# A change to a kernel

A Trainium2 kernel in raw Bass. Each change is traced through the code before it is run; then its result is given, and at the end why.

## The inputs

The reference program's inputs, by name, type and shape:

~~~text
L0_attn_x: float32 [8, 512, 128]
L0_attn_alpha: float32 []
L0_attn_Wq: float32 [128, 128]
L0_attn_bq: float32 [128]
L0_attn_Wk: float32 [128, 128]
L0_attn_bk: float32 [128]
L0_attn_Wv: float32 [128, 128]
L0_attn_bv: float32 [128]
L0_attn_W_o: float32 [16, 8, 8]
L0_attn_Wfc: float32 [128, 128]
L0_attn_bfc: float32 [128]
L0_ffn_router_w: float32 [8, 128]
L0_ffn_expert_bias: float32 [8]
L0_ffn_w1: float32 [8, 256, 128]
L0_ffn_w3: float32 [8, 256, 128]
L0_ffn_w2: float32 [8, 128, 256]
L0_ffn_sw1: float32 [2, 256, 128]
L0_ffn_sw3: float32 [2, 256, 128]
L0_ffn_sw2: float32 [2, 128, 256]
L1_attn_Wq: float32 [128, 128]
L1_attn_Wk: float32 [128, 128]
L1_attn_Wv: float32 [128, 128]
L1_attn_Wo: float32 [128, 128]
L1_ffn_w_g: float32 [8, 128]
L1_ffn_c_fc: float32 [8, 128, 512]
L1_ffn_c_proj: float32 [8, 512, 128]
~~~

## The kernel

This version passes the check below. Parts that the changes do not touch are left out, as marked.

~~~python
from contextlib import ExitStack
import concourse.bass as bass
from concourse import mybir
ALU = mybir.AluOpType
ACT = mybir.ActivationFunctionType
AX = mybir.AxisListType
F32 = mybir.dt.float32
F32R = mybir.dt.float32r
BF16 = mybir.dt.bfloat16
I32 = mybir.dt.int32
P = 128
B, S, D = 8, 512, 128
TOK = B * S
TPC = S // P
TILES = TOK // P
H, HD = 16, 8
# ... lines 17 to 24 left out
WIN = 2 * P
HALO = 64
# ... lines 27 to 29 left out
def macaron(nc, x, alpha, w_qkv0, bias_rows0, wo0, wo0_t, wfc0, router0, expert_bias, up0, down0,
            w_qkv1, wo1, router1, up1, down1, out, stop_after=99):
    ctx = ExitStack()
    with ctx:
# ... lines 34 to 37 left out
        ps = ctx.enter_context(nc.psum_tensor("ps", [P, 8, 512], F32))
        X = sb("X", [P, TILES, D])
        XT = sb("XT", [P, TOK])
        dn1 = sb("dn1", [P, U1, HB1, D])
        ident = sb("ident", [P, P])
        ident_b = sb("ident_b", [P, P], BF16)
        before = sb("before", [P, P], BF16)
# ... lines 45 to 58 left out
        xn = sb("xn", [P, TPC, D])
        xT_c = sb("xT_c", [P, S])
        alpha_s = sb("alpha_s", [P, 1])
        col = sb("col", [P, 24])
        load = {k: sem(f"load_{k}") for k in ("x", "up0", "up1", "rest", "small", "dn1")}
# ... lines 64 to 73 left out
        for n in names:
            kinds = ["tr_done", "xt_copied", "lg_done", "lg_copied", "var_ready", "rstd_ready", "xn_ready"]
            if n == "F1b":
                kinds = []
            if n in ("P", "F0a", "F1a"):
                kinds = [k for k in kinds if k != "lg_copied" and (k != "lg_done" or n == "P")]
            if n == "P":
                kinds.append("split_done")
            if n[0] == "F":
                kinds += ["split_done", "up_done", "pre_done", "hi_done", "lo_done", "down_done", "y_copied", "y_back", "x_added"]
                kinds += ["prod_done", "weighed"] if n[1] == "0" else ["sq_done", "lo_pool"]
# ... lines 85 to 91 stand in the diff
                          "t_ready", "y_exp", "pvh_done"]
            sems[n] = {k: sem(f"{n}_{k}") for k in kinds}
        ENGINES = 4
        LAG, RING, SLOTS = (4, 5), (5, 8), (4, 8)
# ... lines 96 to 103 left out
        def norm_stats_vector(eng, s, i, c):
# ... lines 105 to 111 left out
            eng.tensor_scalar(var_eps[:, :], mv[:, :, 1], EPS, None, ALU.add).then_inc(s["var_ready"], 1)
# ... lines 113 to 119 left out
        def norm_logits_vector(eng, s, i, c, lay, bank=7):
            eng.wait_ge(s["lg_done"], i + 1)
            lg = ps[:, bank, 0:TPC * E].rearrange("p (t e) -> p t e", e=E)
            dst = logits[:, bass.ds(TPC * c, TPC), :]
            eng.tensor_tensor(dst, lg, ebias[:, lay, :].unsqueeze(1).to_broadcast([P, TPC, E]),
                              ALU.add).then_inc(s["lg_copied"], 1)
# ... lines 126 to 128 left out
        def norm_turn_tensor(eng, s, i, bank=6):
# ... lines 130 to 134 left out
        def norm_logits_tensor(eng, s, i, lay, bank=7):
# ... lines 136 to 141 left out
        def norm_scalar(eng, s, i, c, lay, bank=6):
            eng.wait_ge(s["tr_done"], i + 2)
            if lay is not None:
                eng.wait_ge(s["lg_copied"], i + 1)
            eng.activation(xT_c[:, :], ps[:, bank, :], ACT.Copy).then_inc(s["xt_copied"], 1)
            eng.activation(XT[:, bass.ds(c * S, S)], ps[:, bank, :], ACT.Copy).then_inc(s["xt_copied"], 1)
# ... lines 148 to 179 left out
        def split_gpsimd(eng, s, XS, c, p):
            hi, lo = XS[:, p, 0, :], XS[:, p, 1, :]
# ... lines 182 to 184 left out
            eng.tensor_tensor(lo, xt, hi.bitcast(F32), ALU.subtract).then_inc(s["split_done"], 1)
        def ffn_tensor(eng, s, lay, XS, hl, yT, w_hi, w_lo, dn_hi, dn_lo, nxt):
            U, HB, G = ffn_shape(lay)
# ... lines 188 to 191 left out
            def up(c, p, done, j):
# ... lines 193 to 198 left out
                for g in range(G):
                    bank = (j * G + g) % 4
# ... lines 201 to 205 left out
            def down(c, p, done, j):
# ... lines 207 to 216 left out
                y, hi, lo = ps[:, 4 + p, :], hl[:, 0, j % slots, :], hl[:, 1, j % slots, :]
# ... lines 218 to 220 left out
            def turn_back(c, p):
# ... lines 222 to 249 left out
        def gated_scalar(eng, s, h, hl, yT, nxt):
            U, HB, G = ffn_shape(0)
# ... lines 252 to 286 left out
        def squared_scalar(eng, s, h, hl, yT, nxt):
            U, HB, G = ffn_shape(1)
# ... lines 289 to 324 left out
        def gated_vector(eng, s, h, hl, nxt):
            U, HB, G = ffn_shape(0)
# ... lines 327 to 350 left out
        def squared_vector(eng, s, h, hl, cwb, loads, nxt):
            U, HB, G = ffn_shape(1)
# ... lines 353 to 386 left out
        def gated_gpsimd(eng, s, XS, h, cwb, loads, nxt):
            U, HB, G = ffn_shape(0)
# ... lines 389 to 405 left out
        def squared_gpsimd(eng, s, XS, h, hl, nxt):
            U, HB, G = ffn_shape(1)
# ... lines 408 to 429 left out
        def gate_gpsimd(eng):
            eng.tensor_tensor(gated[:, :], half_neg[:, 0:1], half_neg[:, 0:1], ALU.mult)
            eng.drain()
# ... lines 433 to 550 left out
        OUT = 7
# ... lines 552 to 557 left out
        def tail_steps(s, lay, rows_of, on, oT, rden, bank=OUT):
            def turn_out_tensor(eng, n, t):
                eng.wait_ge(s["ot_copied"], TPC * n)
                eng.wait_ge(s["on_ready"], TPC * n + t)
                for g in range(4):
                    last = eng.transpose(ps[:, bank, g * P:(g + 1) * P], rows_of(t, g), ident[:, :])
                last.then_inc(s["on_tr"], 1)
            def divide_vector(eng, n, t):
                eng.wait_ge(s["on_tr"], TPC * n + t + 1)
                v = ps[:, bank, :].rearrange("p (h r) -> p h r", r=32)
                eng.reciprocal(rden, v[:, :, HD])
                eng.drain()
                eng.tensor_tensor(on[:, t, :].rearrange("p (h d) -> p h d", d=HD), v[:, :, 0:HD],
                                  rden.unsqueeze(2).to_broadcast([P, H, HD]), ALU.mult).then_inc(s["on_ready"], 1)
            def turn_back_tensor(eng, n):
                eng.wait_ge(s["on_ready"], TPC * (n + 1))
                for t in range(TPC):
                    last = eng.transpose(ps[:, bank, t * P:(t + 1) * P], on[:, t, :], ident[:, :])
                last.then_inc(s["oT_tr"], 1)
            def copy_back_scalar(eng, n):
                eng.wait_ge(s["oT_tr"], n)
                eng.activation(oT[:, :], ps[:, bank, :], ACT.Copy).then_inc(s["oT_ready"], 1)
            def project_out_tensor(eng, n):
                eng.wait_ge(s["oT_ready"], n)
                for t in range(TPC):
                    last = eng.matmul(ps[:, bank, t * P:(t + 1) * P], oT[:, t * P:(t + 1) * P], out_w[lay][:, :],
                                      start=True, stop=True)
                last.then_inc(s["o_done"], 1)
            def residual_vector(eng, n, chunk):
                eng.wait_ge(s["o_done"], n)
                x_c = tiles_of(chunk)
                eng.tensor_tensor(x_c, x_c, ps[:, bank, :].rearrange("p (t d) -> p t d", d=D),
                                  ALU.add).then_inc(s["x_added"], 1)
            return (turn_out_tensor, divide_vector, turn_back_tensor, copy_back_scalar, project_out_tensor,
                    residual_vector)
        r0 = ExitStack()
        bq_s, bk, bv, bfc = (sb(n, [P, D], F32, r0) for n in ("bq_s", "bk", "bv", "bfc"))
# ... lines 595 to 599 left out
        with ExitStack() as st:
# ... lines 601 to 609 left out
            def body(block):
                s = sems["P"]
                @block.sync
                def _(eng):
# ... lines 614 to 627 left out
                def _(eng):
# ... lines 629 to 652 left out
                def _(eng):
# ... lines 654 to 673 left out
                def _(eng):
# ... lines 675 to 684 left out
                def _(eng):
# ... lines 686 to 702 left out
                    eng.wait_ge(load["small"], 16 * (12 + H))
# ... lines 704 to 715 left out
        def ffn_phase(name, lay, nxt):
# ... lines 717 to 720 left out
            U, HB, G = ffn_shape(lay)
            number = ["F0a", "F0b", "F1a", "F1b"].index(name)
# ... lines 723 to 725 left out
            with ExitStack() as st:
                XS = sb(f"{name}_xs", [P, 2, 2, S], F32R, st)
# ... lines 728 to 742 left out
                def body(block):
# ... lines 744 to 746 left out
                    def _(eng):
                        if lay == 1:
                            eng.wait_ge(bar, ENGINES * b0)
                            eng.dma_start(w_raw, up1).then_inc(load["up1"], 16)
                            eng.dma_start(dn1[:, :, :, :], down1).then_inc(load["dn1"], 16)
                        weights_sync(eng, s, lay, cw_t, cwb, m0 + 3, number)
                    @block.tensor
                    def _(eng):
# ... lines 755 to 758 left out
                        eng.wait_ge(dn_split, number + 1)
# ... lines 760 to 762 left out
                    def _(eng):
                        if lay == 1:
                            eng.wait_ge(load["up1"], 16 * load_number)
                            eng.activation(w_top, w_raw, ACT.Copy).then_inc(up1_top, 1)
                            eng.wait_ge(load["dn1"], 16 * load_number)
                        eng.activation(dn_hi[:, :, :, :], dn_raw[:, :, :, :], ACT.Copy).then_inc(dn_top, 1)
# ... lines 769 to 776 left out
                    def _(eng):
# ... lines 778 to 784 left out
                    def _(eng):
# ... lines 786 to 789 left out
                        eng.wait_ge(dn_top, number + 1)
# ... lines 791 to 798 left out
        def window(t):
            lo, hi = max(0, t * P - HALO), min(S, t * P - HALO + WIN)
            return lo, hi, lo - (t * P - HALO), hi - (t * P - HALO)
        def attn0():
# ... lines 803 to 811 stand in the diff
            state["bar"] += 1
            state["step"] += 5
            with ExitStack() as st:
                def ab(n, shape, dt=F32):
# ... lines 816 to 851 stand in the diff
                    @block.gpsimd
                    def _(eng):
# ... lines 854 to 862 stand in the diff
                            return a[:, :, :, k * HD:(k + 1) * HD].rearrange("p t h r -> p (t h) r")
                        def rows_q(k, p):
                            q3 = qs[:, 0].rearrange("p t (h d) -> p (t h) d", d=HD)
# ... lines 866 to 872 left out
                        def rows_k(k):
                            k3 = qs[:, 1].rearrange("p t (h d) -> p (t h) d", d=HD)
                            gate_gpsimd(eng)
                            eng.tensor_copy(three(KA, 0), k3)
                            eng.tensor_copy(three(KA, 2), k3)
# ... lines 878 to 908 stand in the diff
                        barrier(eng, b0)
                    @block.scalar
                    def _(eng):
# ... lines 912 to 914 left out
                        eng.wait_ge(step, n0 + 3)
                        eng.activation(col[:, 22:23], ps[:, 0, 0:1], ACT.Exp, scale=-1.0).then_inc(step, 1)
                        def input_scalar(chunk):
# ... lines 918 to 956 stand in the diff
                                    take_turned(number, KT[:, (g + 1) % 4, :])
                                if n % 4 == 1:
                                    take_turned(number, QT[:, (g + 1) % 2, :])
                                if n % 4 == 2:
                                    if first and g == 0:
# ... lines 962 to 993 stand in the diff
                    @block.vector
                    def _(eng):
                        norm_credits_vector(eng, s, nxt)
# ... lines 997 to 1009 left out
                        eng.tensor_tensor(col[:, 18:19], col[:, 20:21], col[:, 8:9], ALU.mult)
                        eng.tensor_scalar(col[:, 21:22], col[:, 16:17], col[:, 19:20], 1.0 / (B * D), ALU.mult, ALU.mult)
                        eng.drain()
# ... lines 1013 to 1018 stand in the diff
                        eng.scalar_tensor_tensor(out=dist[:, 1, :], in0=dist[:, 0, :], scalar=-1.0, in1=dist[:, 0, :],
                                                 op0=ALU.mult, op1=ALU.max)
                        eng.drain()
# ... lines 1022 to 1034 left out
                        def take_q(k):
                            eng.wait_ge(s["pj_done"], 3 * k + 1)
                            if not (isinstance(k, int) and k == 0):
                                eng.wait_ge(s["asm_done"], 2 * k - 1)
                            eng.scalar_tensor_tensor(out=qs[:, 0],
# ... lines 1040 to 1042 left out
                                                     op0=ALU.mult, op1=ALU.add).then_inc(s["qs_ready"], 1)
                        def take_k(k):
                            eng.wait_ge(s["pj_done"], 3 * k + 2)
                            if not (isinstance(k, int) and k == 0):
                                eng.wait_ge(s["asm_done"], 2 * k)
# ... lines 1048 to 1067 stand in the diff
                            for n in range(UNITS):
                                maxima(c, p, n)
                                if n == 0:
# ... lines 1071 to 1086 stand in the diff
                        norm_apply_vector(eng, s, B, B - 2)
# ... lines 1088 to 1094 stand in the diff
                        norm_logits_vector(eng, s, B + 1, B - 1, nxt, SPARE)
                        barrier(eng, b0)
                    @block.tensor
                    def _(eng):
                        norm_credits_tensor(eng, s)
                        eng.sem_inc(s["on_tr"], TPC)
                        eng.wait_ge(step, n0 + 2)
                        eng.matmul(ps[:, 0, 0:1], ones_f[:, :], col[:, 20:21], start=True, stop=True).then_inc(step, 1)
                        def project(part):
                            for t in range(TPC):
                                last = eng.matmul(ps[:, SPARE, t * P:(t + 1) * P], xa[:, t * P:(t + 1) * P],
                                                  qkv_w[lay][:, part * D:(part + 1) * D], start=True, stop=True)
                            last.then_inc(s["pj_done"], 1)
                        def turn(number, src, g):
                            eng.wait_ge(s["taken"], number)
                            for t in range(TPC):
                                last = eng.transpose(
                                    ps[:, TURN, t * P:(t + 1) * P],
                                    src[:, t, 4 * g:4 * g + 4, :].rearrange("p h r -> p (h r)").bitcast(F32),
# ... lines 1114 to 1180 stand in the diff
                                    if first and g == 0:
# ... lines 1182 to 1193 stand in the diff
                                        eng.wait_ge(s["asm_done"], 2 * (c + 2))
                                    turn(number, KA, (g + 1) % 4)
                                if n % 4 == 1:
                                    turn(number, QA[:, p if g < 3 else 1 - p], (g + 1) % 4)
                                if n % 4 == 2:
                                    if g > 0:
                                        eng.wait_ge(s["m_ready"], c * HALVES + 8 * g)
                                        turn(number, QA[:, p], g - 1)
                                    elif not first:
                                        eng.wait_ge(s["m_ready"], c * HALVES)
                                        turn(number, QA[:, 1 - p], 3)
                                    else:
                                        eng.wait_ge(s["taken"], number)
                                        eng.sem_inc(s["qk_tr"], 1)
                                u = n - BEHIND
                                if u >= 0:
# ... lines 1210 to 1255 stand in the diff
                            turn_out(eng, B, t)
                        turn_back(eng, B)
                        project_out(eng, B)
# ... lines 1259 to 1263 left out
        def attn1():
# ... lines 1265 to 1268 left out
            GR = H // 2
            UR, YR = 4, 6
            SETS = H // 4
            PAIRS = H // 2
# ... lines 1273 to 1276 left out
            VC = 16
            with ExitStack() as st:
                def ab(n, shape, dt=F32):
                    return sb(f"{name}_{n}", shape, dt, st)
                oT = ab("oT", [P, S])
                xa = ab("xa", [P, S])
                rden = ab("rden", [P, H])
                VA = ab("VA", [P, (TPC * H + 1) * VC])
                QT = ab("QT", [P, GR, S], F32R)
                KT = ab("KT", [P, GR, S], F32R)
                OT = ab("OT", [P, SETS, S])
                Um = ab("U", [P, UR, TPC, S])
                Y = ab("Y", [P, YR - 2, TPC, S])
# ... lines 1290 to 1293 left out
                TURN = 3
# ... lines 1295 to 1299 left out
                def y_two(m, h):
                    n = y_number(m, h)
                    two = Y[:, n:n + 2] if n < YR - 2 else y_more[:, 0:2]
# ... lines 1303 to 1307 left out
                QA = up1_hi[:, :, :].rearrange("p u n -> p (u n)").rearrange("p (h r) -> p h r", r=64)
                KA = up1_lo[:, :, :].rearrange("p u n -> p (u n)").rearrange("p (h r) -> p h r", r=64)
                on = xn
# ... lines 1311 to 1328 left out
                def load_rows_gpsimd(eng, c):
                    eng.wait_ge(s["k_done"], c + 1)
                    gate(eng)
                    eng.tensor_copy(xa[:, :], XT[:, bass.ds(((c + 1) % B) * S, S)]).then_inc(s["xa_ready"], 1)
                def load_values_gpsimd(eng, c, first):
# ... lines 1334 to 1336 left out
                    eng.tensor_copy(xT_c[:, :], XT[:, bass.ds(c * S, S)]).then_inc(s["xv_ready"], 1)
# ... lines 1338 to 1350 left out
                def take_k_vector(eng, k, bank):
# ... lines 1352 to 1358 left out
                    eng.scalar_tensor_tensor(out=KA[:, :, 8:16], in0=k3, scalar=-2.0, in1=KA[:, :, 0:8].bitcast(F32),
                                             op0=ALU.mult, op1=ALU.subtract).then_inc(s["k_taken"], 1)
# ... lines 1361 to 1419 left out
                    eng.tensor_copy((QT, KT)[i % 2][:, i // 2, :], ps[:, bank, :]).then_inc(s["turned"], 1)
# ... lines 1421 to 1469 left out
                    eng.tensor_copy(OT[:, g, :], ps[:, OUT, :]).then_inc(s["ot_copied"], 1)
                def body(block):
                    @block.gpsimd
                    def _(eng):
# ... lines 1474 to 1483 left out
                        def add(c, m, h):
# ... lines 1485 to 1631 left out
                        eng.sem_inc(s["on_tr"], TPC)
                        eng.sem_inc(s["pvh_done"], 1)
                        def outputs(c, m, pair, kts):
                            if kts[0] == 0:
                                eng.wait_ge(s["y_exp"], c * H + 2 * pair + 2)
                                if pair == 0:
                                    eng.wait_ge(s["v_taken"], c + 1)
                                if pair % 2 == 0:
                                    eng.wait_ge(s["ot_copied"], c * SETS + pair // 2)
                            for kt in kts:
                                for h in (2 * pair, 2 * pair + 1):
                                    j = 32 * (h % 4)
                                    v0 = (kt * H + h) * VC
                                    last = eng.matmul(ps[j:j + 32, OUT, :], VA[:, v0:v0 + 32], y_slot(m, h)[:, kt, :],
                                                      start=(kt == 0), stop=(kt == TPC - 1))
                            if kts[-1] == TPC - 1:
                                last.then_inc(s["pvh_done"], 1)
# ... lines 1649 to 1808 left out
    w1 = np.concatenate([a["L0_ffn_sw1"], a["L0_ffn_w1"]], 0)
# ... lines 1810 to 1839 left out
~~~

## The check

Each version is built for the chip and then run in the instruction-level simulator with its race detector on. The run must end, and the outputs must be finite and agree with the reference within bounds. A version can fail by a data race, a semaphore race, a deadlock, NaN or inf, wrong values, a read of memory that it has not written, or a refusal by the build. The simulator fills memory that was never written with NaN and refuses most reads of bytes that still belong to an earlier tile.

## Change 1, to the kernel above

~~~diff
--- before.py
+++ after.py
@@ -85,7 +85,7 @@
             if n[0] == "A":
                 kinds += ["asm_done", "qk_tr", "ot_copied", "on_tr", "on_ready", "oT_tr", "oT_ready", "o_done", "x_added"]
             if n == "A0":
-                kinds += ["xs_ready", "pj_done", "qs_ready", "v_taken", "va_ready", "taken", "sc_done", "half_begun", "m_ready", "s2_done", "exp_done", "pv_done"]
+                kinds += ["xs_ready", "pj_done", "qs_ready", "v_taken", "va_ready", "taken", "kz_ready", "sc_done", "half_begun", "m_ready", "s2_done", "exp_done", "pv_done"]
             if n == "A1":
                 kinds += ["q_done", "k_done", "v_done", "q_taken", "k_taken", "v_taken", "sums_ready", "sides_ready",
                           "recip_ready", "xa_ready", "xv_ready", "turned", "d_done", "g_done", "dp_vector", "u_ready", "s_ready",
@@ -803,9 +803,8 @@
             name, lay, nxt = "A0", 0, 0
             UNITS = 4 * TPC
             HALVES = 2 * UNITS
-            PAIRS = UNITS // 2
             TURNED = 3 * TPC
-            BEHIND, LAST = 7, 8
+            BEHIND, LAST = 8, 9
             TURN, OUT0, SPARE = 3, 6, 7
             s = sems[name]
             b0, n0 = state["bar"], state["step"]
@@ -816,36 +815,32 @@
                     return sb(f"{name}_{n}", shape, dt, st)
                 QA = ab("QA", [P, 2, TPC, H, 32], F32R)
                 KA = ab("KA", [P, TPC, H, 32], F32R)
-                VA = ab("VA", [P, 2, TPC, H, 32])
+                VA = ab("VA", [P, TPC, H, 32])
                 QT = ab("QT", [P, 2, S], F32R)
                 KT = ab("KT", [P, 4, S], F32R)
-                QM = ab("QM", [P, 2, S], F32R)
-                OT = ab("OT", [P, 2, 4, S])
+                KZ = ab("KZ", [P, 2, 4, S], F32R)
+                QZ = ab("QZ", [P, 2, 4, S], F32R)
+                OT = ab("OT", [P, 4, S])
                 rden = ab("rden", [P, H])
-                on = ab("on", [P, TPC, D])
-                oT = ab("oT", [P, S])
-                PT = dn1[:, :, :, :].rearrange("p u b d -> p (u b d)").rearrange("p (n j q) -> p n j q", n=2, j=4)
+                on, oT = xn, xT_c
+                PT = dn1[:, :, :, :].rearrange("p u b d -> p (u b d)").rearrange("p (n k b q) -> p n k b q", n=4, k=2, b=2)
                 xa = ab("xa", [P, S])
                 qs = ab("qs", [P, 2, TPC, D])
                 v_new = ab("v_new", [P, TPC, D])
-                OT_of = [OT[:, p] for p in range(2)]
-                tails = [tail_steps(s, lay, lambda t, g, p=p: OT_of[p][:, g, t * P:(t + 1) * P], on, oT, rden[:, :], SPARE)
-                         for p in range(2)]
-                dist = OT[:, 0, 0:2, :].rearrange("p a q -> p (a q)").rearrange("p (a w) -> p a w", w=WIN)
-                dist_i = OT[:, 0, 2, 0:WIN].bitcast(I32)
+                (turn_out, divide, turn_back, copy_back, project_out, residual) = tail_steps(
+                    s, lay, lambda t, g: OT[:, g, t * P:(t + 1) * P], on, oT, rden[:, :], SPARE)
+                dist = OT[:, 0:2, :].rearrange("p a q -> p (a q)").rearrange("p (a w) -> p a w", w=WIN)
+                dist_i = OT[:, 2, 0:WIN].bitcast(I32)
                 mask = ab("mask", [P, WIN])
+                own = ab("own", [P, 4])
                 mask_b = ab("mask_b", [P, 2 * WIN], BF16)
                 pad_ready = sem("A0_pad_ready")
                 def older(c):
                     return (c + (B - 2)) % B
                 def half_bank(h):
                     return h % 3
-                def half_of(h):
-                    return h // 8, (h % 8) // 4, h % 4
-                def span(m2):
-                    _, _, a, _ = window(2 * m2)
-                    _, _, _, b = window(2 * m2 + 1)
-                    return a, WIN + b
+                def two(bank, w0, w1):
+                    return ps[:, bank, :].rearrange("p (b w) -> p b w", b=2)[:, :, w0:w1]
                 def group_turn(n):
                     return (n // 4) * 3 + n % 4
                 def body(block):
@@ -854,9 +849,11 @@
                         eng.iota(dist_i, pattern=[[1, WIN]], base=-HALO, channel_multiplier=-1)
                         eng.memset(QA[:, :, :, :, :].rearrange("p c t h r -> p (c t h r)").bitcast(F32), 0.0)
                         eng.memset(KA[:, :, :, :].rearrange("p t h r -> p (t h r)").bitcast(F32), 0.0)
-                        eng.memset(VA[:, :, :, :, :].rearrange("p c t h r -> p (c t h r)"), 0.0)
+                        eng.memset(VA[:, :, :, :].rearrange("p t h r -> p (t h r)"), 0.0)
+                        for a in (QZ,):
+                            eng.memset(a[:, :, :, :].rearrange("p n j q -> p (n j q)").bitcast(F32), 0.0)
                         eng.drain()
-                        eng.memset(VA[:, :, :, :, HD:HD + 1].rearrange("p c t h r -> p (c t h) r"), 1.0)
+                        eng.memset(VA[:, :, :, HD:HD + 1], 1.0)
                         eng.memset(KA[:, :, :, 3 * HD:3 * HD + 1].bitcast(F32), 1.0)
                         eng.drain().then_inc(pad_ready, 1)
                         def three(a, k):
@@ -878,31 +875,43 @@
                             eng.drain()
                             eng.tensor_tensor(three(KA, 1), k3, three(KA, 0).bitcast(F32), ALU.subtract)
                             eng.drain().then_inc(s["asm_done"], 1)
-                        def values(k, p):
-                            eng.tensor_tensor(VA[:, p, :, :, 0:HD],
-                                              v_new[:, :, :].rearrange("p t (h d) -> p t h d", d=HD),
-                                              bv[:, :].rearrange("p (h d) -> p h d", d=HD).unsqueeze(1)
-                                              .to_broadcast([P, TPC, H, HD]), ALU.add).then_inc(s["va_ready"], 1)
+                        def spread(number, g):
+                            eng.wait_ge(s["taken"], number + 1)
+                            gate_gpsimd(eng)
+                            for j in range(4):
+                                last = eng.tensor_scalar(KZ[:, g % 2, j, :], KT[:, g, :].bitcast(F32), own[:, j:j + 1],
+                                                         None, ALU.mult)
+                            last.then_inc(s["kz_ready"], 1)
+                        def values(c, done, m):
+                            if done:
+                                eng.wait_ge(s["pv_done"], UNITS * (c - 1) + 13 + m)
+                            eng.tensor_tensor(VA[:, m, :, 0:HD], v_new[:, m, :].rearrange("p (h d) -> p h d", d=HD),
+                                              bv[:, :].rearrange("p (h d) -> p h d", d=HD),
+                                              ALU.add).then_inc(s["va_ready"], 1)
                         eng.wait_ge(s["qs_ready"], 1)
                         rows_q(0, 0)
                         eng.wait_ge(s["qs_ready"], 2)
                         rows_k(0)
-                        eng.wait_ge(s["v_taken"], 1)
-                        values(0, 0)
+                        spread(0, 0)
                         def chunk(c, p, done):
+                            turned = 2 + TURNED * c
+                            spread(turned, 1)
                             norm_gpsimd(eng, s, c)
                             x_c = tiles_of(c)
                             eng.tensor_tensor(x_c, x_c, bfc[:, :].unsqueeze(1).to_broadcast([P, TPC, D]), ALU.add)
+                            spread(turned + 3, 2)
+                            eng.wait_ge(s["v_taken"], c + 1)
+                            values(c, done, 0)
+                            values(c, done, 1)
                             eng.wait_ge(s["qs_ready"], 2 * (c + 1) + 1)
-                            eng.wait_ge(s["qk_tr"], 2 + TURNED * c + 3)
+                            eng.wait_ge(s["qk_tr"], turned + 3)
                             rows_q(c + 1, 1 - p)
+                            values(c, done, 2)
+                            values(c, done, 3)
+                            spread(turned + 6, 3)
                             eng.wait_ge(s["qs_ready"], 2 * (c + 2))
-                            eng.wait_ge(s["qk_tr"], 2 + TURNED * c + 7)
                             rows_k(c + 1)
-                            eng.wait_ge(s["v_taken"], c + 2)
-                            if done:
-                                eng.wait_ge(s["pv_done"], PAIRS * c)
-                            values(c + 1, 1 - p)
+                            spread(turned + 9, 0)
                         all_chunks(eng, chunk)
                         norm_gpsimd(eng, s, B)
                         norm_gpsimd(eng, s, B + 1)
@@ -918,39 +927,44 @@
                             eng.activation(xa[:, :], XT[:, bass.ds(chunk * S, S)], ACT.Copy).then_inc(s["xs_ready"], 1)
                         def take_v(k):
                             eng.wait_ge(s["pj_done"], 3 * (k + 1))
+                            if not (isinstance(k, int) and k == 0):
+                                eng.wait_ge(s["va_ready"], TPC * k)
                             eng.activation(v_new[:, :, :].rearrange("p t d -> p (t d)"), ps[:, SPARE, :],
                                            ACT.Copy).then_inc(s["v_taken"], 1)
                         def take_turned(number, dst):
                             eng.wait_ge(s["qk_tr"], number + 1)
                             eng.activation(dst, ps[:, TURN, :], ACT.Copy).then_inc(s["taken"], 1)
+                        def take_shifted(number, dst):
+                            eng.wait_ge(s["qk_tr"], number + 1)
+                            for j in range(4):
+                                r = 32 * j
+                                last = eng.activation(dst[r:r + 32, j, :], ps[r:r + 32, TURN, :], ACT.Copy)
+                            last.then_inc(s["taken"], 1)
                         def weights(c, u):
-                            n, pair = UNITS * c + u, PAIRS * c + u // 2
-                            m2 = u // 2 % 2
-                            a, b = span(m2)
+                            m, n = u % 4, UNITS * c + u
+                            _, _, w0, w1 = window(m)
                             for i in range(2):
                                 eng.wait_ge(s["s2_done"], 2 * n + i + 1)
-                                if not (isinstance(pair, int) and pair < 2):
-                                    eng.wait_ge(s["pv_done"], pair - 1)
-                                eng.activation(PT[:, m2, 2 * (u % 2) + i, a:b], ps[:, 4 + i, a:b],
+                                if not (isinstance(n, int) and n < 4):
+                                    eng.wait_ge(s["pv_done"], n - 3)
+                                eng.activation(PT[:, m, i, :, w0:w1], two(4 + i, w0, w1),
                                                ACT.Exp).then_inc(s["exp_done"], 1)
-                        def copy_out(c, p, g):
-                            eng.wait_ge(s["pv_done"], PAIRS * c + 2 * g + 2)
-                            eng.wait_ge(s["on_tr"], TPC * c)
-                            eng.activation(OT[:, p, g, :], ps[:, OUT0, :], ACT.Copy).then_inc(s["ot_copied"], 1)
-                        copy_back = tails[0][3]
+                        def copy_out(c, g):
+                            eng.wait_ge(s["pv_done"], UNITS * c + 4 * g + 4)
+                            eng.wait_ge(s["on_tr"], TPC * (c + 1))
+                            eng.activation(OT[:, g, :], ps[:, OUT0, :], ACT.Copy).then_inc(s["ot_copied"], 1)
                         input_scalar(0)
-                        take_v(0)
                         take_turned(0, KT[:, 0, :])
                         take_turned(1, QT[:, 0, :])
                         def chunk(c, p, done):
                             first = done == 0
                             for n in range(UNITS):
-                                if n % 4 == 3:
+                                if n % 4 == (LAST + 3) % 4:
                                     v = n - LAST
                                     if v >= 0:
-                                        copy_out(c, p, v // 4)
+                                        copy_out(c, v // 4)
                                     elif not first:
-                                        copy_out(c - 1, 1 - p, (v + UNITS) // 4)
+                                        copy_out(c - 1, (v + UNITS) // 4)
                                 g = n // 4
                                 number = 2 + TURNED * c + group_turn(n)
                                 if n % 4 == 0:
@@ -962,32 +976,32 @@
                                         eng.wait_ge(s["qk_tr"], number + 1)
                                         eng.sem_inc(s["taken"], 1)
                                     else:
-                                        take_turned(number, QM[:, (g + 3) % 2, :])
+                                        take_shifted(number, QZ[:, (g + 3) % 2])
                                 u = n - BEHIND
                                 if u >= 0:
                                     weights(c, u)
                                 elif not first:
                                     weights(c - 1, u + UNITS)
+                                if n == 1:
+                                    take_v(c)
                                 if n == 2:
-                                    norm_scalar(eng, s, c, older(c), nxt, SPARE)
-                                if n == 3:
                                     eng.wait_ge(s["pj_done"], 3 * (c + 1))
                                     input_scalar((c + 1) % B)
-                                if n == 7:
-                                    take_v(c + 1)
-                                if n == 12 and not first:
+                                if n == 3:
+                                    norm_scalar(eng, s, c, older(c), nxt, SPARE)
+                                if n == 13 and not first:
                                     copy_back(eng, c)
                         all_chunks(eng, chunk)
-                        for n in range(LAST + 1):
+                        for n in range(LAST):
+                            if n % 4 == (LAST + 3) % 4 and n < LAST - 1:
+                                copy_out(B - 1, (n - LAST + UNITS) // 4)
                             if n == 2:
-                                take_turned(2 + TURNED * B, QM[:, 1, :])
-                            if n == 3:
-                                copy_out(B - 1, 1, 2)
+                                take_shifted(2 + TURNED * B, QZ[:, 1])
                             if n < BEHIND:
                                 weights(B - 1, n + UNITS - BEHIND)
-                            if n == 2:
+                            if n == 3:
                                 norm_scalar(eng, s, B, B - 2, nxt, SPARE)
-                        copy_out(B - 1, 1, 3)
+                        copy_out(B - 1, 3)
                         copy_back(eng, B)
                         norm_scalar(eng, s, B + 1, B - 1, nxt, SPARE)
                         barrier(eng, b0)
@@ -1013,6 +1027,8 @@
                         eng.scalar_tensor_tensor(out=col[:, 20:21], in0=col[:, 18:19], scalar=ident[:, 0:1],
                                                  in1=col[:, 21:22], op0=ALU.mult, op1=ALU.add)
                         eng.drain().then_inc(step, 1)
+                        eng.tensor_reduce(own[:, :], ident[:, :].rearrange("p (j r) -> p j r", r=32)[:, :, 0:3 * HD],
+                                          AX.X, ALU.add)
                         eng.wait_ge(pad_ready, 1)
                         eng.tensor_copy(dist[:, 0, :], dist_i)
                         eng.drain()
@@ -1048,20 +1064,20 @@
                             eng.tensor_tensor(qs[:, 1], ps[:, SPARE, :].rearrange("p (t d) -> p t d", d=D),
                                               bk[:, :].unsqueeze(1).to_broadcast([P, TPC, D]),
                                               ALU.add).then_inc(s["qs_ready"], 1)
-                        divide, residual = tails[0][1], tails[0][5]
                         take_q(0)
                         take_k(0)
                         def maxima(c, p, n):
-                            for h in (2 * n, 2 * n + 1):
-                                g, t2, j = half_of(h)
+                            g, t = n // 4, n % 4
+                            _, _, w0, w1 = window(t)
+                            for i in range(2):
+                                h = 2 * n + i
                                 eng.wait_ge(s["sc_done"], c * HALVES + h + 1)
                                 eng.sem_inc(s["half_begun"], 1)
-                                for t in (2 * t2, 2 * t2 + 1):
-                                    _, _, w0, w1 = window(t)
-                                    part = ps[:, half_bank(h), (t % 2) * WIN + w0:(t % 2) * WIN + w1]
+                                for b in range(2):
+                                    part = ps[:, half_bank(h), b * WIN + w0:b * WIN + w1]
                                     last = eng.tensor_tensor_reduce(
                                         part, part, mask[:, w0:w1], -1.0, 3e38, ALU.add, ALU.min,
-                                        QA[:, p, t, 4 * g + j, 3 * HD:3 * HD + 1].bitcast(F32))
+                                        QA[:, p, t, 4 * g + 2 * i + b, 3 * HD:3 * HD + 1].bitcast(F32))
                                 last.then_inc(s["m_ready"], 1)
                         def chunk(c, p, done):
                             first = done == 0
@@ -1071,16 +1087,16 @@
                                     norm_stats_vector(eng, s, c, older(c))
                                 if n == 1:
                                     norm_apply_vector(eng, s, c, older(c))
-                                if n == 4:
+                                if n == 5:
                                     norm_logits_vector(eng, s, c, older(c), nxt, SPARE)
-                                if n == 5:
+                                if n == 6:
                                     take_q(c + 1)
-                                if n == 6:
+                                if n == 7:
                                     take_k(c + 1)
                                 if not first:
                                     if 8 <= n < 8 + TPC:
                                         divide(eng, c, n - 8)
-                                    if n == 14:
+                                    if n == 15:
                                         residual(eng, c, last_chunk(c))
                         all_chunks(eng, chunk)
                         norm_stats_vector(eng, s, B, B - 2)
@@ -1088,7 +1104,6 @@
                         norm_logits_vector(eng, s, B, B - 2, nxt, SPARE)
                         for t in range(TPC):
                             divide(eng, B, t)
-                        eng.wait_ge(s["va_ready"], B + 1)
                         residual(eng, B, B - 1)
                         norm_stats_vector(eng, s, B + 1, B - 1)
                         norm_apply_vector(eng, s, B + 1, B - 1)
@@ -1114,67 +1129,56 @@
                                     ident[:, :])
                             last.then_inc(s["qk_tr"], 1)
                         def scores(c, n, first):
-                            for h in (2 * n, 2 * n + 1):
-                                g, t2, j = half_of(h)
+                            g, t = n // 4, n % 4
+                            lo, hi, w0, w1 = window(t)
+                            for i in range(2):
+                                h = 2 * n + i
                                 if h >= 3:
                                     eng.wait_ge(s["m_ready"], c * HALVES + h - 2)
                                 elif not first and h < 2:
                                     eng.wait_ge(s["m_ready"], c * HALVES + h - 1)
-                                r = 32 * j
-                                for t in (2 * t2, 2 * t2 + 1):
-                                    lo, hi, w0, w1 = window(t)
-                                    last = eng.matmul(ps[:, half_bank(h), (t % 2) * WIN + w0:(t % 2) * WIN + w1],
-                                                      QT[r:r + 24, g % 2, t * P:(t + 1) * P],
-                                                      KT[r:r + 24, g, lo:hi], start=True, stop=True)
-                                last.then_inc(s["sc_done"], 1)
+                                eng.matmul(two(half_bank(h), w0, w1), QT[:, g % 2, t * P:(t + 1) * P],
+                                           KZ[:, g % 2, 2 * i:2 * i + 2, lo:hi], start=True,
+                                           stop=True).then_inc(s["sc_done"], 1)
                         def shifted(c, u, taken=None):
-                            g, m2 = u // 4, u // 2 % 2
+                            g, m = u // 4, u % 4
                             n = UNITS * c + u
-                            a, b = span(m2)
-                            if u % 4 == 0:
+                            lo, hi, w0, w1 = window(m)
+                            if m == 0:
                                 eng.wait_ge(s["taken"], taken or 2 + TURNED * c + (6, 9, 12, 15)[g])
                             for i in range(2):
-                                r = 32 * (2 * (u % 2) + i)
                                 if not (isinstance(n, int) and n == 0):
                                     eng.wait_ge(s["exp_done"], 2 * n - 1 + i)
-                                eng.matmul(ps[:, 4 + i, a:b], ident_b[:, :], mask_b[:, a:b], start=True, stop=False,
-                                           skip_group_check=True)
-                                for m in (2 * m2, 2 * m2 + 1):
-                                    lo, hi, w0, w1 = window(m)
-                                    last = eng.matmul(ps[:, 4 + i, (m % 2) * WIN + w0:(m % 2) * WIN + w1],
-                                                      KT[r:r + 25, g, m * P:(m + 1) * P], QM[r:r + 25, g % 2, lo:hi],
-                                                      start=False, stop=True, skip_group_check=True)
-                                last.then_inc(s["s2_done"], 1)
-                        def outputs(c, p, u):
-                            if u % 2 == 0:
-                                return
-                            g, m2 = u // 4, u // 2 % 2
+                                eng.matmul(two(4 + i, w0, w1), ident_b[:, :],
+                                           mask_b[:, :].rearrange("p (b w) -> p b w", b=2)[:, :, w0:w1], start=True,
+                                           stop=False, skip_group_check=True)
+                                eng.matmul(two(4 + i, w0, w1), KT[:, g, m * P:(m + 1) * P],
+                                           QZ[:, g % 2, 2 * i:2 * i + 2, lo:hi], start=False, stop=True,
+                                           skip_group_check=True).then_inc(s["s2_done"], 1)
+                        def outputs(c, u):
+                            g, m = u // 4, u % 4
                             n = UNITS * c + u
+                            lo, hi, w0, w1 = window(m)
                             eng.wait_ge(s["exp_done"], 2 * n + 2)
-                            if u == 1:
-                                eng.wait_ge(s["va_ready"], c + 1)
-                            if m2 == 0 and not (isinstance(n, int) and n == 1):
+                            if g == 0:
+                                eng.wait_ge(s["va_ready"], TPC * c + m + 1)
+                            if m == 0 and not (isinstance(n, int) and n == 0):
                                 eng.wait_ge(s["ot_copied"], TPC * c + g)
-                            for m in (2 * m2, 2 * m2 + 1):
-                                lo, hi, w0, w1 = window(m)
-                                for j in range(4):
-                                    last = eng.matmul(ps[32 * j:32 * j + 32, OUT0, lo:hi], VA[:, p, m, 4 * g + j, :],
-                                                      PT[:, m2, j, (m % 2) * WIN + w0:(m % 2) * WIN + w1],
-                                                      start=(m == 0), stop=(m == TPC - 1), skip_group_check=True)
+                            for j in range(4):
+                                last = eng.matmul(ps[32 * j:32 * j + 32, OUT0, lo:hi], VA[:, m, 4 * g + j, :],
+                                                  PT[:, m, j // 2, j % 2, w0:w1], start=(m == 0), stop=(m == TPC - 1),
+                                                  skip_group_check=True)
                             last.then_inc(s["pv_done"], 1)
                         eng.wait_ge(s["xs_ready"], 1)
                         project(0)
                         eng.wait_ge(s["qs_ready"], 1)
                         project(1)
-                        eng.wait_ge(s["qs_ready"], 2)
-                        project(2)
                         eng.wait_ge(step, n0 + 5)
                         eng.wait_ge(s["asm_done"], 2)
                         turn(0, KA, 0)
                         turn(1, QA[:, 0], 0)
                         def chunk(c, p, done):
                             first = done == 0
-                            turn_out, turn_back, project_out = (tails[1 - p][k] for k in (0, 2, 4))
                             for n in range(UNITS):
                                 g = n // 4
                                 if n % 4 == 0:
@@ -1182,12 +1186,13 @@
                                         eng.wait_ge(s["taken"], 2)
                                     else:
                                         eng.wait_ge(s["taken"], TURNED * c + (1, 4, 7, 10)[g])
+                                    eng.wait_ge(s["kz_ready"], TPC * c + g + 1)
                                 scores(c, n, first)
                                 v = n - LAST
                                 if v >= 0:
-                                    outputs(c, p, v)
+                                    outputs(c, v)
                                 elif not first:
-                                    outputs(c - 1, 1 - p, v + UNITS)
+                                    outputs(c - 1, v + UNITS)
                                 number = 2 + TURNED * c + group_turn(n)
                                 if n % 4 == 0:
                                     if g == 3:
@@ -1210,46 +1215,44 @@
                                     shifted(c, u)
                                 elif not first:
                                     shifted(c - 1, u + UNITS)
-                                if n == 2:
-                                    eng.wait_ge(s["v_taken"], c + 1)
+                                if n == 1:
+                                    eng.wait_ge(s["qs_ready"], 2 * (c + 1))
                                     if done == 2:
                                         eng.wait_ge(s["x_added"], c - 1)
+                                    project(2)
+                                if n == 3:
+                                    eng.wait_ge(s["v_taken"], c + 1)
                                     norm_turn_tensor(eng, s, c, SPARE)
-                                if n == 4:
+                                if n == 5:
                                     norm_logits_tensor(eng, s, c, nxt, SPARE)
-                                if n == 5:
+                                if n == 6:
                                     eng.wait_ge(s["lg_copied"], c + 2)
                                     eng.wait_ge(s["xs_ready"], c + 2)
                                     project(0)
-                                if n == 6:
+                                if n == 7:
                                     eng.wait_ge(s["qs_ready"], 2 * (c + 1) + 1)
                                     project(1)
-                                if n == 7:
-                                    eng.wait_ge(s["qs_ready"], 2 * (c + 2))
-                                    project(2)
                                 if not first:
                                     if n == 8:
-                                        eng.wait_ge(s["v_taken"], c + 2)
+                                        eng.wait_ge(s["qs_ready"], 2 * (c + 2))
                                     if 8 <= n < 8 + TPC:
                                         turn_out(eng, c, n - 8)
                                     if n == 12:
                                         turn_back(eng, c)
-                                    if n == 13:
+                                    if n == 14:
                                         project_out(eng, c)
                         all_chunks(eng, chunk)
-                        turn_out, turn_back, project_out = (tails[1][k] for k in (0, 2, 4))
                         for n in range(LAST):
-                            outputs(B - 1, 1, n + UNITS - LAST)
+                            outputs(B - 1, n + UNITS - LAST)
                             if n == 2:
                                 eng.wait_ge(s["m_ready"], B * HALVES)
                                 turn(2 + TURNED * B, QA[:, 1], 3)
                             if n < BEHIND:
                                 shifted(B - 1, n + UNITS - BEHIND, 2 + TURNED * B + 1)
-                            if n == 2:
-                                eng.wait_ge(s["v_taken"], B + 1)
+                            if n == 3:
                                 eng.wait_ge(s["x_added"], B - 1)
                                 norm_turn_tensor(eng, s, B, SPARE)
-                            if n == 4:
+                            if n == 5:
                                 norm_logits_tensor(eng, s, B, nxt, SPARE)
                         eng.wait_ge(s["lg_copied"], B + 2)
                         for t in range(TPC):
~~~

### Trace

1. Hunks in order.
 - Semaphore list: adds `kz_ready` to A0.
 - Constants: `PAIRS` goes; `BEHIND, LAST` become 8, 9.
 - Buffers: `VA` and `OT` lose a copy, `QM` goes, `KZ`, `QZ` and `own` arrive, `on, oT = xn, xT_c`, and `PT` becomes a 4x2x2x256 view.
 - GpSimd: zeroes `QZ`, adds `spread`, makes `values` per key tile, drops the `qk_tr` wait before `rows_k`.
 - Scalar: `take_shifted`, per-unit `weights`, new `copy_out` waits, moved `take_v`, `input_scalar`, `norm_scalar`, new tail.
 - Vector: computes `own`, `maxima` per unit, logits/take/residual one step later, drops the final `va_ready` wait.
 - Tensor: full-height `scores` and `shifted`, per-unit `outputs`, `project(2)` moved to n=1, tail loop now with 8 and 9.

2. Who writes the new names first? `own` is reduced from `ident` over 24 of each 32 columns, so own[p,j] is 1 for p in 32j..32j+23. The Vector drain after `tensor_copy(dist...)` precedes `take_q(0)`, whose `qs_ready` GpSimd awaits before `spread(0, 0)`. `KZ[:, g % 2, j, :]` is written over all 128 partitions. `QZ` is zeroed, then `take_shifted` fills only rows r..r+31 of slot j, at starts 0/32/64/96. All are written before being read.

3. Do the new matmuls compute the same scores? `KZ` zeroes rows outside head j and row 24, so a 128-row contraction gives the 24-row product. In `shifted`, row 24 multiplies KA's 1.0 by the stored maximum, and other heads' rows meet zeros in `QZ`. The moving operand is 2 x 256 = 512 columns at most, one bank, as the Trainium skill's PSUM page requires. Head 4g+2i+b agrees between `scores`, `maxima` and `PT[:, m, j // 2, j % 2]`.

4. Can `spread` overwrite `KZ` in use? Group 2 goes to slot 0 after `taken` reaches turned+4. That take follows the tensor turn at n=4, behind scores n=0..3. Group 0 of the next chunk follows the turn at n=12, behind scores n=8..11. `kz_ready` is 1 after the prologue and 4c+g+1 is awaited at each group. This closes.

5. Does dropping the `qk_tr` wait expose KA? `spread(turned + 6, 3)` waits for `taken` >= turned+7, and the scalar take waited for `qk_tr` >= turned+7. The old threshold is still met.

6. Can `xn` and `xT_c` collide between norm and tail? `divide` waits `on_tr`, from a transpose after `norm_turn_tensor`. `copy_back` waits `oT_tr`, after `norm_logits_tensor`. The next `norm_scalar` waits `tr_done`, after `project_out`. The next `norm_apply_vector` follows `residual`, which waited `o_done`, after `turn_back`. The TensorE page says matmuls complete in program order, so these chains hold.

7. `VA`, `PT`, `OT` reuse. `values` for m waits pv_done 16(c-1)+13+m, the count after unit 12+m, the last reader. `weights` for n waits n-3, the count after unit n-4 in that slot. `copy_out` waits on_tr 4(c+1): four initial credits plus four for each of chunks 0..c-1. These arrive at tensor n=8..11, before `copy_out(c, 0)` at scalar n=12. No cycle there.

8. Bank 7 order: `project(2)` at n=1 waits `qs_ready` 2(c+1) and `x_added`; `norm_turn_tensor` at n=3 waits `v_taken`; `project(0)` waits `lg_copied`. `pj_done` runs 3c+3, 3c+4, 3c+5, matching `take_v(c)`, `take_q(c+1)`, `take_k(c+1)`. The final Vector wait on `va_ready` is replaced by tensor waiting `va_ready` before outputs and then `o_done`.

9. `taken` in a middle chunk. In `shifted`, m == 0 at n=8, 12, and next n=0, 4, with thresholds 2+12c+6, 9, 12, 15. The takes at n=6, 10, 14 and next n=2 bring exactly those counts. So group 2 begins at next n=0 having needed only the n=14 take, and group 3 begins at next n=4 after the n=2 take. This closes inside the loop.

10. The tail. The call is `shifted(B - 1, n + UNITS - BEHIND, 2 + TURNED * B + 1)`. With BEHIND 8, n=0 gives u = 8, so m = 0. The test `if m == 0:` then executes `eng.wait_ge(s["taken"], taken or ...)` with taken = 2+96+1 = 99. Is 99 reachable at that point? The prologue makes 2 increments, each of 8 chunks makes 3 per group over 4 groups, 12 in all, giving 98. (The first chunk's skipped turn still increments through `sem_inc`.)

11. The 99th increment comes from scalar `take_shifted(2 + TURNED * B, QZ[:, 1])` at tail n=2, which waits qk_tr >= 99. That value comes from `turn(2 + TURNED * B, QA[:, 1], 3)`, issued by tensor only at its tail n=2. Tensor is standing at n=0 in front of it, on one in-order stream. Scalar at n=0 can do `copy_out(B - 1, 1)` but its `weights(B - 1, 8)` waits `s2_done` from the blocked `shifted`. Neither side advances.

12. Could the old constants have hidden this? With BEHIND 7, n=0 gave u = 9, and the first u divisible by 4 was 12 at n=3, after the turn at n=2. There 99 was right. Now u = 8 takes group 3's threshold although its own would be 2+84+12 = 98, already met. No other printed line increments `taken`.

13. Space grows by 32 KiB for `KZ` and `QZ`, less 8 for `VA`, 4 for `QM`, 8 for `OT` and 4 for `on` and `oT`: 8 KiB net per partition; the total cannot be formed from the printed lines.

14. Weighing: the tracing of slots, banks and aliasing found no race or wrong operand. The tail wait for 99 is certain on every schedule, since the only increment to 99 lies behind it. The run is expected to stop with tensor on `taken` and scalar on `s2_done` after the eighth chunk. A build refusal over space is the remaining, weaker possibility.

Verdict before the run: it deadlocks (chance of passing: 3 in 100).

### Result

The version deadlocked.

~~~text
DeadlockException: Deadlock detected!
simulate(): machine quiescent with 8 timeline(s) still parked — deadlock:
  Core 0: PE waits for ACT, ACT waits for PE.
  The program has branches, so an instruction said to be still to come may never run.
  Core 0: PE is stuck at I-7484 (EventSemaphore, just before kernel.py:1152): A0_taken (Sem161) is 98 and must be >= 99. ACT I-4412 (Activation, kernel.py:941) would add 1, but comes 11 instructions after I-4397, where ACT is stuck.
  Core 0: ACT is stuck at I-4397 (EventSemaphore, just before kernel.py:950): A0_s2_done (Sem166) is 240 and must be >= 241. PE I-7486 (Matmult, kernel.py:1155) would add 1, but comes 2 instructions after I-7484, where PE is stuck; 15 more instructions would add to it.
  Core 0: PL is stuck at I-3436 (TensorTensor, kernel.py:128): A0_var_ready (Sem144) is 9 and must be >= 10. DVE I-5509 (TensorScalarPtr, kernel.py:112) would add 1, but comes 25 instructions after I-5479, where DVE is stuck.
  Core 0: DVE is stuck at I-5479 (TensorTensor, kernel.py:124): A0_lg_done (Sem142) is 8 and must be >= 9. PE I-7566 (Matmult, kernel.py:139) would add 1, but comes 62 instructions after I-7484, where PE is stuck; 1 more instruction would add to it.
  Core 0: SP is stuck at I-7655 (EventSemaphore, just before kernel.py:436): barrier_Pool_Activation_PE_DVE_SP_release (Sem97) is 0 and must be >= 1. PL I-7658 (EventSemaphore, just before kernel.py:183) would add 4, but comes 5 instructions after I-3436, whe
~~~

## Trying a fix

Steps 10 to 12 found this fault. PE's I-7484 is the tail's `shifted` at unit 8, with `A0_taken` at 98 against 99; ACT's I-4397 needs `A0_s2_done` 241, the first score of that unit. Group 2 must ask for 98, group 3 for 99.

~~~diff
--- before.py
+++ after.py
@@ -1249,5 +1249,5 @@
                                 turn(2 + TURNED * B, QA[:, 1], 3)
                             if n < BEHIND:
-                                shifted(B - 1, n + UNITS - BEHIND, 2 + TURNED * B + 1)
+                                shifted(B - 1, n + UNITS - BEHIND, 2 + TURNED * B + n // 4)
                             if n == 3:
                                 eng.wait_ge(s["x_added"], B - 1)
~~~

The wait is made only at tail n=0 and n=4, so it asks for 98, already present, and then for 99, which scalar supplies at n=2 after tensor's turn. `copy_out` for groups 1 and 2 follows units 7 and 11, and `ot_copied` reaches 30 and 31 before units 8 and 12 need them. No buffer is added. The remaining risk is a race or a wrong value in the tail or a later phase, hidden until now. Chance of passing: 86 in 100.

The patched version passed the check.

The run confirms that 98 for group 2 and 99 for group 3 let the tail drain, and no second fault showed on the simulated schedule; the patched version was not run on a chip. The patch cures the fault: each group's wait now asks for the take that fills its own slot of `QZ`. It takes back no part of the change. At the other trips `m == 0` is false, so the passed number is unused.

## Why change 1 failed

The rule that decides the case is in the code: an engine's stream cannot pass its own wait. Before the change the wait stood under `if u % 4 == 0:`, and `BEHIND` 7 put the tail's first such u after the turn. A chip would hang too (not run); the Trainium skill's page on debugging hangs lists unsatisfiable semaphore waits as a cause.

The trace in hindsight. The verdict before the run was right, and by the real cause. Steps 10 and 11 decided it, and step 12 correctly named what hid the fault before. Those three steps hold.

Step 6 rests partly on left-out lines, the bodies of the norm functions. The space doubt in step 13 is settled, since the version was built and ran. The race and aliasing steps are supported by the patched version, which differs from the failing one only in the one call.

To carry over. When a pipeline's lag constant changes, rerun the drain loop by hand: for each fixed semaphore threshold passed there, find which trip now takes it and whether the increment that meets it can come without anything that stands behind that wait in its own stream.
